# A change to a kernel

A Trainium2 kernel in raw Bass. Each change is traced through the code before it is run; then its result is given, and at the end why.

## The inputs

From the reference program:

~~~python
kernel_name = 'mk_xattn_ffn_d1_seqx_r4_57a114'
~~~

The reference program's inputs, by name, type and shape:

~~~text
x: float32 [2, 1024, 256]
ctx_1024: float32 [2, 77, 256]
mask_BxS2_if1: int32 [2, 77]
L0_xattn_W: float32 [256, 256]
L0_xattn_diagonal: float32 [256]
L0_ffn_in_proj_w: float32 [768, 256]
L0_ffn_in_proj_b: float32 [768]
L0_ffn_out_proj_w: float32 [256, 256]
L0_ffn_out_proj_b: float32 [256]
L0_ffn_ln1_g: float32 [256]
L0_ffn_ln1_b: float32 [256]
L0_ffn_ln2_g: float32 [256]
L0_ffn_ln2_b: float32 [256]
L0_ffn_wg: float32 [256, 8]
L0_ffn_w1: float32 [8, 256, 1024]
L0_ffn_b1: float32 [8, 1024]
L0_ffn_w2: float32 [8, 1024, 256]
L0_ffn_b2: float32 [8, 256]
~~~

## The kernel

This version passes the check below. Parts that the changes do not touch are left out, as marked.

~~~python
from contextlib import ExitStack
import concourse.bass as bass
from concourse import mybir
ALU = mybir.AluOpType
ACT = mybir.ActivationFunctionType
AX = mybir.AxisListType
F32 = mybir.dt.float32
BF16 = mybir.dt.bfloat16
I32 = mybir.dt.int32
P = 128
EPS = 1e-5
NEG = -10000.0
K, V, Q = 0, 1, 2
def block_kernel(nc, x, ctx_in, mask, w_x, diag, w_in, b_in, w_out, b_out, g1, be1, g2, be2,
                 wg, w1, b1, w2, b2, out, xdisp):
    L, N, D = x.shape
    S2 = ctx_in.shape[1]
    E, _, FF = w1.shape
    NJ = N // P
    T = L * NJ
    DC = D // P
    FT = FF // P
# ... lines 23 to 25 left out
    PW = L * D
# ... lines 27 to 29 left out
    TA0 = NJ - 2
    assert L == 2 and NJ == E and DC == 2 and FT == 8 and NJ % 2 == 0 and CAP == 2 * P
    with ExitStack() as ctx:
# ... lines 33 to 40 left out
        disp_lj = disp[:, :, :].rearrange("p (l j) w -> p j l w", l=L)
# ... lines 42 to 47 left out
        xres = sb("xres", [P, PW])
        h_sb = sb("h_sb", [P, 2, PW])
# ... lines 50 to 56 left out
        o_sb = sb("o_sb", [P, PW])
# ... lines 58 to 64 left out
        zn = sb("zn", [P, PW])
        zw = sb("zw", [P, PW])
# ... lines 67 to 111 left out
        WW = 2 * DC * FF
        w1_sb = slots_f[:, 0:WW].rearrange("p (b c f) -> p b c f", b=2, c=DC)
        w2_sb = slots_f[:, WW:2 * WW].rearrange("p (b t d) -> p b t d", b=2, t=FT)
# ... lines 115 to 119 left out
        rows = {n: sb(f"row_{n}", [P, D]) for n in ("bq", "bv", "bo", "g1", "be1", "g2", "be2")}
# ... lines 121 to 123 left out
        before = sb("before", [P, P], BF16)
# ... lines 125 to 129 left out
        base = x_sb
        disp_f = disp[:, :, :].rearrange("p t w -> p (t w)")
        zo, zt = disp_f[:, 0:NJ * PW], disp_f[:, NJ * PW:2 * NJ * PW]
        TA, TB, WA, WB, AC, BQ, BV, BK = [bank(n) for n in
                                          ("tpA", "tpB", "w1tA", "w1tB", "w12acc", "psQ", "psVQ", "psKV")]
        s_xl0, s_xl1, s_xlr = sem("x0_loaded"), sem("x1_loaded"), sem("xrest_loaded")
        s_wx, s_ctx, s_win, s_wo = sem("wx_loaded"), sem("ctx_loaded"), sem("win_loaded"), sem("wo_loaded")
        s_small, s_rows, s_b2 = sem("small_loaded"), sem("rows_loaded"), sem("b2_loaded")
        s_w1 = [sem("w1_loaded0"), sem("w1_loaded1")]
        s_w2 = [sem("w2_loaded0"), sem("w2_loaded1")]
# ... lines 140 to 143 left out
        s_xn, s_xnTp, s_xnT = sem("xn_ready"), sem("xnT_psum"), sem("xnT_copied")
# ... lines 145 to 147 left out
        s_h, s_hTp, s_hT, s_hd = sem("h_ready"), sem("hT_psum"), sem("hT_copied"), sem("hdiffT_ready")
        s_qp, s_kp, s_kvd, s_qv = sem("q_v_psum"), sem("k_v_diff_psum"), sem("k_v_diff_copied"), sem("q_v_biased")
        s_pd, s_pe2, s_o = sem("score_diff_ready"), sem("pair_exp_ready"), sem("o_ready")
        s_oTp, s_oT, s_prp = sem("oT_psum"), sem("oT_copied"), sem("projected_psum")
        s_r, s_y1 = sem("r_ready"), sem("y1_ready")
        s_y1Tp, s_y1T, s_lgp, s_lg = sem("y1T_psum"), sem("y1T_copied"), sem("logits_psum"), sem("logits_copied")
        s_wTp, s_wT = sem("w1T_psum"), sem("w1T_copied")
        s_w12p, s_w12, s_bp, s_b12 = sem("w12_psum"), sem("w12_copied"), sem("b12_step"), sem("b12_accumulated")
# ... lines 156 to 159 left out
        s_rs = {n: sem(f"rstd_{n}_ready") for n in "xhybz"}
# ... lines 161 to 163 left out
        s_zn, s_zw, s_based, s_bst = [sem(n) for n in ("zn_ready", "zw_ready", "base_ready", "base_stored")]
# ... lines 165 to 174 left out
        def pair(t, j):
            return t[:, bass.ds(j * PW, PW)].rearrange("p (l d) -> p l d", l=L)
        def both(t):
            return t.rearrange("p (l d) -> p l d", l=L)
        @block.sync
        def _(sp):
            for l in range(L):
                sp.dma_start(x_v[:, l, 0:1, :], x_t[:, l, 0:1, :]).then_inc(s_xl0, 16)
            sp.dma_start(w_raw[:, :, :], w_x.rearrange("(c p) d -> p c d", p=P)).then_inc(s_wx, 16)
            sp.dma_start(ctx_sb[:, :, :], ctx_in.rearrange("l s d -> s l d")).then_inc(s_ctx, 16)
            for l in range(L):
# ... lines 186 to 198 stand in the diff
            sp.wait_ge(s_zd, 16 * 4)
            sp.dma_start(b12, b2.rearrange("(a e) d -> a (e d)", a=1)).then_inc(s_b2, 16)
            out_t = out.rearrange("l (j p) d -> p l j d", p=P)
            with sp.Fori(1, NJ // 2) as i:
                for par in range(2):
                    e = i * 2 + par
                    sp.wait_ge(s_w12p, e - 1)
                    sp.dma_start(w1_sb[:, par, :, :], w1[bass.ds(e, 1)].rearrange("e (c p) f -> p (e c) f", p=P)).then_inc(s_w1[par], 16)
                    sp.wait_ge(s_b12, e - 1)
                    sp.dma_start(w2_sb[:, par, :, :], w2[bass.ds(e, 1)].rearrange("e (t p) d -> p (e t) d", p=P)).then_inc(s_w2[par], 16)
                    sp.wait_ge(s_based, e - 1)
                    sp.dma_start(out_t[:, :, bass.ds(e - 2, 1), :].rearrange("p l j d -> p (l j) d"), pair(base, e - 2)).then_inc(s_bst, 16)
            for j in range(NJ - 2, NJ):
                sp.wait_ge(s_based, j + 1)
                sp.dma_start(out_t[:, :, j], pair(base, j)).then_inc(s_bst, 16)
            sp.wait_ge(s_scat, 16 * T)
            sp.wait_ge(s_w12p, E)
            sp.wait_ge(s_b12, E)
            for e in range(E):
                sp.dma_start(slots[:, e, :, :], xe_rows[:, e]).then_inc(s_xe[e], 16)
            sp.wait_ge(s_out, 16 * 2 * E)
        @block.gpsimd
        def _(pool):
# ... lines 222 to 228 left out
            def rstd(n, j):
                pool.wait_ge(s_var[n], j + 1)
                if n == "z" and j:
                    pool.wait_ge(s_rs[n], j)
                var, dst = (mvz[:, j, :, 1], rsz[:, j, :]) if n == "z" else (mv[n][:, :, 1], rs[n][:, :])
                pool.tensor_tensor(ve[n][:, :], var, epst[:, :], ALU.add).then_inc(s_ve[n], 1)
                pool.wait_ge(s_ve[n], j + 1)
                pool.tensor_tensor(dst, ve[n][:, :], mhalf[:, :], ALU.pow).then_inc(s_rs[n], 1)
            def constants():
                pool.memset(ones[:, :], 1.0).then_inc(s_const, 1)
                pool.memset(onesb[:, :], 1.0).then_inc(s_zw, 1)
# ... lines 240 to 247 left out
            def scatter(t):
                pool.indirect_dma_start(out=xdisp, out_offset=bass.IndirectOffsetOnAxis(ap=slot[:, t:t + 1], axis=0),
                                        in_=disp[:, t, :], in_offset=None,
                                        bounds_check=E * CAP - 1, oob_is_err=False).then_inc(s_scat, 16)
            def step(j, par, cross, proj, ahead):
                if ahead:
                    rstd("x", j + 1)
# ... lines 255 to 265 stand in the diff
                    pool.tensor_tensor(disp_lj[:, bass.ds(j, 1), :, D:2 * D].rearrange("p j l d -> p (j l) d"), both(xres[:, :]),
# ... lines 267 to 272 stand in the diff
            step(0, 0, True, False, True)
            pool.wait_ge(s_setT, 3)
            pool.wait_ge(s_wT, 1)
# ... lines 276 to 292 stand in the diff
            pool.wait_ge(s_slot, 2)
            for t in range(TA0, T):
                scatter(t)
            rstd("z", 0)
            for e in range(E):
                if e + 1 < E:
                    rstd("z", e + 1)
# ... lines 300 to 308 left out
        def _(act):
# ... lines 310 to 327 left out
            def w1T_copy(j, k):
                act.wait_ge(s_wTp, j * 4 + (k + 1))
                b = (WA, WB)[k % 2]
                copy(w1T[:, 2 * k:2 * k + 2, :].rearrange("p t d -> p (t d)"), b[:, :], s_wT)
            def w12_copy(e):
                act.wait_ge(s_w12p, e + 1)
                copy(w12[:, bass.ds(e * (DC * D), DC * D)], AC[:, :], s_w12)
            def gates(n, a, b):
                act.wait_ge(s_gsh, n)
                act.activation(gex[:, a:b, :], gsh[:, a:b, :], ACT.Exp).then_inc(s_gex, 1)
            def hT_copy(j):
                act.wait_ge(s_hTp, j)
                copy(hT[:, :, :].rearrange("p c n -> p (c n)"), TA[:, :], s_hT)
            def oT_copy(j):
                act.wait_ge(s_oTp, j - 1)
                copy(oT[:, :, :].rearrange("p c n -> p (c n)"), TA[:, :], s_oT)
            def kvd_copy(j):
                act.wait_ge(s_kp, j)
                copy(kvd[:, :], BK[:, :], s_kvd)
            def pair_exp(j):
                act.wait_ge(s_pd, j)
                act.activation(pe2[:, :, :], dm[:, :, :], ACT.Exp, scale=HD ** -0.5).then_inc(s_pe2, 1)
            def y1_copies(j, par):
# ... lines 351 to 409 stand in the diff
                    c = (e * 2 + s) * D
                    last = act.activation(zo[:, c:c + D], zt[:, c:c + D], ACT.Identity, scale=rsz[:, e, s:s + 1], bias=nmr[:, e, s:s + 1])
                last.then_inc(s_zh, 1)
            for e in range(E):
                act.wait_ge(s_xeTp, e + 1)
                copy(xeT[:, e % 2, :, :].rearrange("p c n -> p (c n)"), (TA, TB)[e % 2][:, :], s_xeT)
# ... lines 416 to 420 left out
        def _(dve):
            def norm_stats(n, src, j, steps, at, rstd=True):
                for l in range(L):
                    dve.bn_stats(st[n][:, l, :], src[:, l, :]).then_inc(s_ln[n], 1)
                dve.wait_ge(s_ln[n], j * steps + (at + L))
                dve.tensor_copy(counts[:, :], st[n][:, :, 0])
                for l in range(L):
                    last = dve.bn_aggr(mv[n][:, l, :], st[n][:, l, :])
                last.then_inc(s_var[n], 1)
                if rstd:
                    dve.wait_ge(s_rs[n], j + 1)
            def normed(n, dst, src, l):
                return dve.tensor_scalar(dst, src, mv[n][:, l, 0:1], rs[n][:, l:l + 1], ALU.subtract, ALU.mult)
            def cross_in(j):
                norm_stats("x", pair(x_sb, j), j, 2, 0)
                for l in range(L):
                    last = normed("x", xn[:, l * D:(l + 1) * D], x_sb[:, bass.ds(j * PW + l * D, D)], l)
                last.then_inc(s_xn, 1)
            def scores_shift(j):
                dve.wait_ge(s_nm, 1)
                dve.wait_ge(s_scp, j + 1)
                for l in range(L):
# ... lines 443 to 449 stand in the diff
                if not isinstance(j, int) or j > 0:
                    dve.wait_ge(s_xb, j)
                dve.wait_ge(s_ln["h"], j * 3 + 1)
                for l in range(L):
# ... lines 454 to 460 stand in the diff
                    last = normed("h", h_sb[:, par, l * D:(l + 1) * D], xres[:, l * D:(l + 1) * D], l)
                last.then_inc(s_h, 1)
            def diff(j):
# ... lines 464 to 475 stand in the diff
                dve.wait_ge(s_att, base + 3)
                dve.tensor_reduce(dsc[:, :], prod[:, :].rearrange("p (g d) -> p g d", d=HD), AX.X, ALU.add).then_inc(s_att, 1)
                dve.wait_ge(s_att, base + 4)
                dve.tensor_scalar(dm[:, 0, :], dsc[:, :], 0.0, None, ALU.min).then_inc(s_att, 1)
                dve.tensor_scalar(dm[:, 1, :], dsc[:, :], -1.0, 0.0, ALU.mult, ALU.min).then_inc(s_pd, 1)
            def attention_b(j):
                base = (j - 1) * NATT
                dve.wait_ge(s_pe2, j)
                dve.tensor_tensor(psum2[:, :], pe2[:, 0, :], pe2[:, 1, :], ALU.add).then_inc(s_att, 1)
                dve.wait_ge(s_att, base + 6)
                dve.reciprocal(prec[:, :], psum2[:, :]).then_inc(s_att, 1)
                dve.wait_ge(s_att, base + 7)
                dve.tensor_tensor(pr[:, :], pe2[:, 0, :], prec[:, :], ALU.mult).then_inc(s_att, 1)
                dve.wait_ge(s_att, base + 8)
                for l in range(L):
                    dve.tensor_tensor(prod[:, l * D:(l + 1) * D].rearrange("p (h d) -> p h d", d=HD),
                                             kvd[:, D:2 * D].rearrange("p (h d) -> p h d", d=HD),
                                             pr[:, l * H:(l + 1) * H].unsqueeze(2).broadcast_to([P, H, HD]), ALU.mult).then_inc(s_att, 1)
                dve.wait_ge(s_att, base + 10)
                if not isinstance(j, int) or j > 1:
                    dve.wait_ge(s_oTp, j - 1)
                for l in range(L):
                    dve.tensor_tensor(o_sb[:, l * D:(l + 1) * D], prod[:, l * D:(l + 1) * D], v1b[:, :], ALU.add).then_inc(s_o, 1)
            def project_a(j, par):
                dve.wait_ge(s_prp, j - 1)
                dve.wait_ge(s_hb, j - 1)
                dve.tensor_tensor(r_sb[:, :], TA[:, :], hb[:, par, :], ALU.add).then_inc(s_r, 1)
                dve.wait_ge(s_r, j - 1)
                norm_stats("y", both(r_sb[:, :]), j - 2, 4, 0, False)
            def project_b(j, par):
                dve.wait_ge(s_var["y"], j - 1)
                for l in range(L):
                    dve.scalar_tensor_tensor(rg[:, l * D:(l + 1) * D], r_sb[:, l * D:(l + 1) * D], mv["y"][:, l, 0:1],
                                             rows["g1"][:, :], ALU.subtract, ALU.mult).then_inc(s_ln["y"], 1)
                dve.wait_ge(s_rs["y"], j - 1)
                dve.wait_ge(s_ln["y"], (j - 2) * 4 + 4)
                for l in range(L):
                    last = dve.scalar_tensor_tensor(y1[:, par, l * D:(l + 1) * D], rg[:, l * D:(l + 1) * D], rs["y"][:, l:l + 1],
                                                    rows["be1"][:, :], ALU.mult, ALU.add)
                last.then_inc(s_y1, 1)
                dve.wait_ge(s_y1, j - 1)
                norm_stats("b", both(y1[:, par, :]), j - 2, 2, 0, False)
            def base_norm(j, par):
                dve.wait_ge(s_rs["b"], j - 1)
                if not isinstance(j, int) or j > 2:
                    dve.wait_ge(s_zw, j - 1)
                for l in range(L):
                    last = normed("b", zn[:, l * D:(l + 1) * D], y1[:, par, l * D:(l + 1) * D], l)
                last.then_inc(s_zn, 1)
            def logits_copy(j):
# ... lines 526 to 533 stand in the diff
                    if k < 2:
                        ins = dve.tensor_scalar(acc, w2_sb[:, par, k, :], b1T[:, k, bass.ds(e, 1)], None, ALU.mult)
                    else:
                        dve.wait_ge(s_bp, e * FT + (k - 1))
                        ins = dve.scalar_tensor_tensor(acc, w2_sb[:, par, k, :], b1T[:, k, bass.ds(e, 1)], acc, ALU.mult, ALU.add)
# ... lines 539 to 567 stand in the diff
            dve.tensor_scalar(nmask[:, :, :].rearrange("p l s -> p (l s)"), mask_i[:, :], 1.0, NEG, ALU.subtract, ALU.mult).then_inc(s_nm, 1)
            dve.wait_ge(s_w12, 1)
            dve.wait_ge(s_x2, 1)
            for c in range(DC):
# ... lines 572 to 587 stand in the diff
                ins.then_inc(s_g, 1)
                dve.wait_ge(s_g, n[0])
            def choose(k, a, b):
                lg = logits[:, :, :, :].rearrange("p l j e -> p (l j) e")[:, a:b, :]
                wide = lambda t: t.unsqueeze(2).broadcast_to([P, b - a, E])
                revb = rev[:, :].unsqueeze(1).broadcast_to([P, b - a, E])
# ... lines 594 to 597 left out
                then(dve.tensor_tensor(rank[:, a:b, :], ismax[:, a:b, :], revb, ALU.mult))
                then(dve.tensor_reduce(first[:, a:b], rank[:, a:b, :], AX.X, ALU.max))
                dve.tensor_tensor(hot[:, a:b, :], revb, wide(first[:, a:b]), ALU.is_equal).then_inc(s_hot, 1)
            def route(k, a, b):
                dve.wait_ge(s_hot, k)
                dve.wait_ge(s_gex, k)
                then(dve.tensor_reduce(gsum[:, a:b], gex[:, a:b, :], AX.X, ALU.add))
                then(dve.reciprocal(disp[:, a:b, GATE], gsum[:, a:b]))
                dve.wait_ge(s_pos, k)
                if k == 1:
                    then(dve.tensor_scalar(disp[:, :, TOK], tokrow[:, :], TB[:, T * E:T * E + 1], None, ALU.add))
                then(dve.tensor_tensor(posh[:, a:b, :], TB[:, a * E:b * E].rearrange("p (t e) -> p t e", e=E), hot[:, a:b, :], ALU.mult))
                then(dve.tensor_reduce(loc[:, a:b], posh[:, a:b, :], AX.X, ALU.add))
                dve.tensor_scalar(over[:, a:b], loc[:, a:b], float(CAP), float(2 * E * CAP), ALU.is_ge, ALU.mult).then_inc(s_g, 1)
                n[0] += 1
                then(dve.scalar_tensor_tensor(slotf[:, a:b], first[:, a:b], -float(CAP), loc[:, a:b], ALU.mult, ALU.add))
                dve.scalar_tensor_tensor(slot[:, a:b], slotf[:, a:b], float(E * CAP), over[:, a:b], ALU.add, ALU.add).then_inc(s_slot, 1)
# ... lines 615 to 635 stand in the diff
                dve.tensor_tensor(b12[:, k * 512:(k + 1) * 512], b[0:1, :], b12[:, k * 512:(k + 1) * 512], ALU.add).then_inc(s_b12r, 1)
            def expert_sum(e):
                dve.wait_ge(s_yep, e + 1)
                dve.tensor_scalar(toki[:, e, :], slots[:, e, :, TOK], float(NTOK), None, ALU.add).then_inc(s_z, 1)
                for s in range(2):
                    c = (e * 2 + s) * D
                    dve.scalar_tensor_tensor(zt[:, c:c + D], (BV, BK)[e % 2][:, s * D:(s + 1) * D], slots[:, e, s, GATE:GATE + 1],
                                             slots[:, e, s, 0:D], ALU.mult, ALU.add).then_inc(s_z, 1)
# ... lines 644 to 651 left out
            def minus_mean_rstd(e):
                dve.wait_ge(s_var["z"], e + 1)
                dve.wait_ge(s_rs["z"], e + 1)
                dve.scalar_tensor_tensor(nmr[:, e, :], mvz[:, e, :, 0], -1.0, rsz[:, e, :], ALU.mult, ALU.mult).then_inc(s_nmr, 1)
            def expert_out(e):
                zs = both(zo[:, e * 2 * D:(e + 1) * 2 * D])
                dve.wait_ge(s_zh, e + 1)
                dve.tensor_tensor(zs, zs, rows["g2"][:, :].unsqueeze(1).broadcast_to([P, 2, D]), ALU.mult).then_inc(s_zg, 1)
                dve.wait_ge(s_zg, e + 1)
                dve.tensor_tensor(zs, zs, slots[:, e, :, D:2 * D], ALU.add).then_inc(s_zo, 1)
# ... lines 662 to 669 left out
        def _(pe):
# ... lines 671 to 704 left out
            pe.wait_ge(s_wT, 1)
            pe.wait_ge(s_y1T, 1)
# ... lines 707 to 709 left out
            def w1_transpose(e, k, par):
                b = (WA, WB)[k % 2]
                pe.wait_ge(s_wT, e * 4 + (k if k >= 2 else 1))
                for a in range(2):
                    for c in range(DC):
                        last = pe.transpose(b[:, a * D + c * P:a * D + (c + 1) * P], w1_sb[:, par, c, (2 * k + a) * P:(2 * k + a + 1) * P], ident[:, :])
                last.then_inc(s_wTp, 1)
            def w12_part(c, t0, t1, par):
# ... lines 718 to 725 stand in the diff
            def transposes(b, src):
                for c in range(DC):
                    for l in range(L):
                        last = pe.transpose(b[:, (c * L + l) * P:(c * L + l + 1) * P], src[:, l * D + c * P:l * D + (c + 1) * P], ident[:, :])
                return last
            def query_value(j):
                pe.wait_ge(s_hT, j)
                if not isinstance(j, int) or j > 1:
                    pe.wait_ge(s_qv, j - 1)
                for c in range(DC):
                    pe.matmul(BQ[:, 0:D], hT[:, c, 0:P], winT[:, c, Q * D:(Q + 1) * D], start=(c == 0), stop=(c == DC - 1))
                for c in range(DC):
                    last = pe.matmul(BV[:, :], hT[:, c, P:2 * P], winT[:, c, V * D:(Q + 1) * D], start=(c == 0), stop=(c == DC - 1))
                last.then_inc(s_qp, 1)
            def key_value_diff(j):
                pe.wait_ge(s_hd, j)
                if not isinstance(j, int) or j > 1:
                    pe.wait_ge(s_kvd, j - 1)
                    pe.wait_ge(s_lg, j - 1)
                for c in range(DC):
                    last = pe.matmul(BK[:, :], hdT[:, c, :], winT[:, c, K * D:(V + 1) * D], start=(c == 0), stop=(c == DC - 1))
                last.then_inc(s_kp, 1)
            def out_projection(j):
                pe.wait_ge(s_oT, j - 1)
                for l in range(L):
                    for c in range(DC):
                        last = pe.matmul(TA[:, l * D:(l + 1) * D], oT[:, c, l * P:(l + 1) * P], woT[:, c, :], start=(c == 0), stop=(c == DC - 1))
                last.then_inc(s_prp, 1)
            def y1_transposes(j, par):
                pe.wait_ge(s_y1, j - 1)
                transposes(TA, y1[:, par, :]).then_inc(s_y1Tp, 1)
            def router_logits(j):
                pe.wait_ge(s_y1T, j)
                for l in range(L):
# ... lines 760 to 821 stand in the diff
                    pe.wait_ge(s_xres, NJ * L)
                    pe.matmul(TB[:, T * E:T * E + 1], before[:, :], onesb[:, 0:1], start=True, stop=True)
                pe.matmul(TB[:, a * E:b * E], before[:, :], hot[:, a:b, :].rearrange("p t e -> p (t e)"), start=True, stop=False)
                for t in range(b - 1):
                    f = max(t + 1, a)
# ... lines 827 to 879 stand in the diff
            for k, b in enumerate((WA, WB, BV, BK)):
                pe.matmul(b[0:1, :], ones[:, 0:1], b12p[:, k * 512:(k + 1) * 512], start=True, stop=True).then_inc(s_b12p, 1)
            def slots_transposed(e):
                pe.wait_ge(s_xe[e], 16)
                for c in range(DC):
                    for s in range(2):
                        last = pe.transpose((TA, TB)[e % 2][:, (c * 2 + s) * P:(c * 2 + s + 1) * P],
# ... lines 887 to 924 left out
~~~

## The check

Each version is built for the chip and then run in the instruction-level simulator with its race detector on. The run must end, and the outputs must be finite and agree with the reference within bounds. A version can fail by a data race, a semaphore race, a deadlock, NaN or inf, wrong values, a read of memory that it has not written, or a refusal by the build. The simulator fills memory that was never written with NaN and refuses most reads of bytes that still belong to an earlier tile. The race detector takes semaphore waits and drains, with what follows from them, as order. Queue order serves between TensorE's matmuls and transposes, except in the row-tile case below; on another engine it does not order a compute instruction's write after an earlier compute instruction's read, whatever the distance. It also counts as data races, when nothing orders them, two engines on one PSUM bank and 32-partition quadrant, reads included; two matmuls from different row tiles of one tiling mode into one bank and quadrant; and two Pool instructions in which different Q7 cores both read or both write the same 16 partitions, the cores being counted from each operand's start partition. A wait on an engine's compute instruction covers its earlier compute instructions. Most reads of SBUF or PSUM bytes last written under another tensor's name are refused, padding included.

## Change 1, to the kernel above

~~~diff
--- before.py
+++ after.py
@@ -186,13 +186,14 @@
                 sp.dma_start(x_v[:, l, 1:2, :], x_t[:, l, 1:2, :]).then_inc(s_xl1, 16)
             sp.dma_start(win_raw[:, :, :], w_in.rearrange("(c p) d -> p c d", p=P)).then_inc(s_win, 16)
             sp.dma_start(wo_raw[:, :, :], w_out.rearrange("(c p) d -> p c d", p=P)).then_inc(s_wo, 16)
+            sp.dma_start(w1_sb[:, 0, :, :], w1[0].rearrange("(c p) f -> p c f", p=P)).then_inc(s_w1[0], 16)
+            sp.dma_start(w2_sb[:, 0, :, :], w2[0].rearrange("(t p) d -> p t d", p=P)).then_inc(s_w2[0], 16)
             for n, v in (("bq", b_in[0:D]), ("bv", b_in[2 * D:3 * D]), ("bo", b_out), ("g1", g1), ("be1", be1), ("g2", g2), ("be2", be2)):
                 sp.dma_start(rows[n][:, :], v.partition_broadcast(P)).then_inc(s_rows, 16)
             for l in range(L):
                 sp.dma_start(x_v[:, l, 2:NJ, :], x_t[:, l, 2:NJ, :]).then_inc(s_xlr, 16)
-            for e in range(2):
-                sp.dma_start(w1_sb[:, e, :, :], w1[e].rearrange("(c p) f -> p c f", p=P)).then_inc(s_w1[e], 16)
-                sp.dma_start(w2_sb[:, e, :, :], w2[e].rearrange("(t p) d -> p t d", p=P)).then_inc(s_w2[e], 16)
+            sp.dma_start(w1_sb[:, 1, :, :], w1[1].rearrange("(c p) f -> p c f", p=P)).then_inc(s_w1[1], 16)
+            sp.dma_start(w2_sb[:, 1, :, :], w2[1].rearrange("(t p) d -> p t d", p=P)).then_inc(s_w2[1], 16)
             sp.wait_ge(s_zero, 1)
             for q in range(4):
                 sp.dma_start(xdisp[q * CAP * 2:(q + 1) * CAP * 2].rearrange("(p r) d -> p (r d)", p=P), zero[:, :]).then_inc(s_zd, 16)
@@ -255,11 +256,6 @@
                 if proj:
                     rstd("y", j - 2)
                     rstd("b", j - 2)
-                    pool.wait_ge(s_zn, j - 1)
-                    pool.tensor_tensor(both(zw[:, :]), both(zn[:, :]), rows["g2"][:, :].unsqueeze(1).broadcast_to([P, L, D]), ALU.mult).then_inc(s_zw, 1)
-                    pool.wait_ge(s_zw, j)
-                    pool.tensor_tensor(pair(base, j - 2), both(zw[:, :]),
-                                       disp_lj[:, bass.ds(j - 2, 1), :, D:2 * D].rearrange("p j l d -> p (j l) d"), ALU.add).then_inc(s_based, 1)
                 if cross:
                     rstd("h", j)
                     pool.wait_ge(s_xres, j * L + L)
@@ -267,6 +263,12 @@
                                        rows["be2"][:, :].unsqueeze(1).broadcast_to([P, L, D]), ALU.add).then_inc(s_xb, 1)
                     pool.wait_ge(s_h, j + 1)
                     pool.tensor_tensor(both(hb[:, par, :]), both(h_sb[:, par % 2, :]), rows["bo"][:, :].unsqueeze(1).broadcast_to([P, L, D]), ALU.add).then_inc(s_hb, 1)
+                if proj:
+                    pool.wait_ge(s_zn, j - 1)
+                    pool.tensor_tensor(both(zw[:, :]), both(zn[:, :]), rows["g2"][:, :].unsqueeze(1).broadcast_to([P, L, D]), ALU.mult).then_inc(s_zw, 1)
+                    pool.wait_ge(s_zw, j)
+                    pool.tensor_tensor(pair(base, j - 2), both(zw[:, :]),
+                                       disp_lj[:, bass.ds(j - 2, 1), :, D:2 * D].rearrange("p j l d -> p (j l) d"), ALU.add).then_inc(s_based, 1)
             rstd("x", 0)
             constants()
             pool.wait_ge(s_rows, 16 * 7)
@@ -276,17 +278,19 @@
             pool.wait_ge(s_lg, 1)
             pool.wait_ge(s_y1T, 1)
             pool.memset(zero, 0.0).then_inc(s_zero, 1)
-            step(1, 1, True, False, True)
+            step(1, 1, True, False, False)
+            rstd("x", 2)
             with pool.Fori(1, NJ // 2 - 1) as i:
                 for par in range(2):
                     step(i * 2 + par, par, True, True, True)
             step(NJ - 2, 0, True, True, True)
             step(NJ - 1, 1, True, True, False)
             pool.wait_ge(s_zd, 16 * 4)
-            step(NJ, 0, False, True, False)
             pool.wait_ge(s_y1c, NJ - 2)
             pool.wait_ge(s_slot, 1)
             for t in range(TA0):
+                if t == TA0 // 2:
+                    step(NJ, 0, False, True, False)
                 scatter(t)
             step(NJ + 1, 1, False, True, False)
             pool.wait_ge(s_y1c, NJ)
@@ -351,59 +355,68 @@
                 act.wait_ge(s_y1Tp, j - 1)
                 copy(y1T[:, :, :].rearrange("p c n -> p (c n)"), TA[:, :], s_y1T)
                 copy(disp_lj[:, bass.ds(j - 2, 1), :, 0:D].rearrange("p j l d -> p (j l) d"), both(y1[:, par, :]), s_y1c)
-            def step(j, par, attn, proj):
-                if proj:
-                    w1T_copy(j - 2, 0)
-                    w1T_copy(j - 2, 1)
-                if attn:
-                    hT_copy(j)
+            def xnT_copy(j):
                 act.wait_ge(s_xnTp, j + 1)
                 copy(xnT[:, :, :].rearrange("p c n -> p (c n)"), TB[:, :], s_xnT)
-                if proj:
-                    oT_copy(j)
+            def x1T_relu(j):
                 act.wait_ge(s_x1p, j + 1)
                 act.activation(x1T[:, :, :].rearrange("p c n -> p (c n)"), TB[:, :], ACT.Relu).then_inc(s_x1, 1)
-                if attn:
-                    kvd_copy(j)
-                if proj:
-                    w1T_copy(j - 2, 2)
-                    w1T_copy(j - 2, 3)
+            def scores_exp(j):
                 act.wait_ge(s_shift, j + 1)
                 for l in range(L):
                     last = act.activation(probs[:, l, :], shifted[:, l, :], ACT.Exp, scale=-1.0,
                                           bias=nmax[:, l:l + 1], accum_out=esum[:, l:l + 1])
                 last.then_inc(s_probs, 1)
+            def probsT_copy(j):
                 act.wait_ge(s_prTp, j + 1)
                 copy(probsT[:, :], TB[0:S2, 256:512], s_prT)
-                if attn:
-                    pair_exp(j)
-                if proj:
-                    y1_copies(j, par)
-                    w12_copy(j - 2)
-            step(0, 0, False, False)
-            step(1, 1, True, False)
+            xnT_copy(0)
+            w1T_copy(0, 0)
+            x1T_relu(0)
+            w1T_copy(0, 1)
+            scores_exp(0)
+            probsT_copy(0)
+            w1T_copy(0, 2)
+            w1T_copy(0, 3)
+            xnT_copy(1)
+            x1T_relu(1)
+            hT_copy(1)
+            scores_exp(1)
+            probsT_copy(1)
+            kvd_copy(1)
+            pair_exp(1)
+            w12_copy(0)
             with act.Fori(1, NJ // 2) as i:
                 for par in range(2):
-                    step(i * 2 + par, par, True, True)
-            w1T_copy(E - 2, 0)
-            w1T_copy(E - 2, 1)
-            hT_copy(NJ)
-            oT_copy(NJ)
-            gates(1, 0, TA0)
-            w1T_copy(E - 2, 2)
-            kvd_copy(NJ)
-            w1T_copy(E - 2, 3)
-            pair_exp(NJ)
-            y1_copies(NJ, 0)
-            w12_copy(E - 2)
+                    j = i * 2 + par
+                    w1T_copy(j - 1, 0)
+                    w1T_copy(j - 1, 1)
+                    hT_copy(j)
+                    xnT_copy(j)
+                    oT_copy(j)
+                    x1T_relu(j)
+                    kvd_copy(j)
+                    w1T_copy(j - 1, 2)
+                    w1T_copy(j - 1, 3)
+                    scores_exp(j)
+                    probsT_copy(j)
+                    y1_copies(j, par)
+                    w12_copy(j - 1)
+                    pair_exp(j)
             w1T_copy(E - 1, 0)
             w1T_copy(E - 1, 1)
+            hT_copy(NJ)
+            gates(1, 0, TA0)
+            kvd_copy(NJ)
+            oT_copy(NJ)
+            w1T_copy(E - 1, 2)
+            pair_exp(NJ)
+            w1T_copy(E - 1, 3)
+            y1_copies(NJ, 0)
             oT_copy(NJ + 1)
-            w1T_copy(E - 1, 2)
-            w1T_copy(E - 1, 3)
+            w12_copy(E - 1)
             y1_copies(NJ + 1, 1)
             gates(2, TA0, T)
-            w12_copy(E - 1)
             def z_norm(e):
                 act.wait_ge(s_nmr, e + 1)
                 for s in range(2):
@@ -443,7 +456,7 @@
                     last = dve.tensor_tensor_reduce(out=shifted[:, l, :], in0=TB[:, l * S2:(l + 1) * S2], in1=nmask[:, l, :],
                                                     scale=1.0, scalar=3.0e38, op0=ALU.add, op1=ALU.min, accum_out=nmax[:, l:l + 1])
                 last.then_inc(s_shift, 1)
-            def cross_out(j, par):
+            def cross_a(j):
                 dve.wait_ge(s_probs, j + 1)
                 dve.reciprocal(rsum[:, :], esum[:, :]).then_inc(s_ln["h"], 1)
                 dve.wait_ge(s_attp, j + 1)
@@ -454,7 +467,9 @@
                     dve.scalar_tensor_tensor(xres[:, l * D:(l + 1) * D], TB[:, l * D:(l + 1) * D], rsum[:, l:l + 1],
                                              x_sb[:, bass.ds(j * PW + l * D, D)], ALU.mult, ALU.add).then_inc(s_xres, 1)
                 dve.wait_ge(s_xres, j * L + L)
-                norm_stats("h", both(xres[:, :]), j, 3, 1)
+                norm_stats("h", both(xres[:, :]), j, 3, 1, False)
+            def cross_b(j, par):
+                dve.wait_ge(s_rs["h"], j + 1)
                 if not isinstance(j, int) or j > 1:
                     dve.wait_ge(s_hb, j - 1)
                 for l in range(L):
@@ -464,12 +479,13 @@
                 dve.wait_ge(s_hT, j)
                 dve.tensor_tensor(hdT[:, :, :], hT[:, :, 0:P], hT[:, :, P:2 * P], ALU.subtract).then_inc(s_hd, 1)
             NATT = 10
-            def attention_a(j):
-                base = (j - 1) * NATT
+            def attention_bias(j):
                 dve.wait_ge(s_qp, j)
                 dve.tensor_tensor(qb[:, 0:D], BQ[:, 0:D], rows["bq"][:, :], ALU.add).then_inc(s_att, 1)
                 dve.tensor_tensor(qb[:, D:2 * D], BV[:, D:2 * D], rows["bq"][:, :], ALU.add).then_inc(s_att, 1)
                 dve.tensor_tensor(v1b[:, :], BV[:, 0:D], rows["bv"][:, :], ALU.add).then_inc(s_qv, 1)
+            def attention_a(j):
+                base = (j - 1) * NATT
                 dve.wait_ge(s_kvd, j)
                 dve.wait_ge(s_att, base + 2)
                 dve.tensor_tensor(both(prod[:, :]), both(qb[:, :]), kvd[:, 0:D].unsqueeze(1).broadcast_to([P, L, D]), ALU.mult).then_inc(s_att, 1)
@@ -526,8 +542,8 @@
                 dve.wait_ge(s_lgp, j - 1)
                 dve.tensor_copy(logits[:, :, bass.ds(j - 2, 1), :].rearrange("p l j e -> p (l j) e"),
                                 BK[:, 0:L * E].rearrange("p (l e) -> p l e", l=L)).then_inc(s_lg, 1)
-            def bias_sum(e, half, par):
-                dve.wait_ge(s_w2[par], half * 16)
+            def bias_sum(e, loaded, par):
+                dve.wait_ge(s_w2[par], loaded)
                 odd = b12p[:, bass.ds(e * D, D)]
                 for k in range(FT):
                     acc = (b12t[:, :], odd)[k % 2]
@@ -539,29 +555,22 @@
                     ins.then_inc(s_bp, 1)
                 dve.wait_ge(s_bp, e * FT + FT)
                 dve.tensor_tensor(odd, odd, b12t[:, :], ALU.add).then_inc(s_b12, 1)
-            def step(j, half, par, cross, attn, proj, ahead):
-                if attn:
-                    diff(j)
-                if ahead:
+            def step(j, loaded, par, last=False):
+                diff(j)
+                if not last:
                     dve.wait_ge(s_xnTp, j + 1)
                     cross_in(j + 1)
-                if proj:
-                    bias_sum(j - 2, half, par)
-                    project_a(j, par)
-                if cross:
-                    scores_shift(j)
-                if proj:
-                    project_b(j, par)
-                if attn:
-                    attention_a(j)
-                if proj:
-                    base_norm(j, par)
-                if cross:
-                    cross_out(j, par)
-                if attn:
-                    attention_b(j)
-                if proj:
-                    logits_copy(j)
+                bias_sum(j - 1, loaded, 1 - par)
+                project_a(j, par)
+                scores_shift(j)
+                project_b(j, par)
+                attention_bias(j)
+                cross_a(j)
+                attention_a(j)
+                cross_b(j, par)
+                attention_b(j)
+                base_norm(j, par)
+                logits_copy(j)
             dve.wait_ge(s_xl0, 16 * L)
             cross_in(0)
             dve.wait_ge(s_small, 64)
@@ -572,16 +581,29 @@
                 last = dve.tensor_scalar(x2n[:, c, :], WB[:, c * L * S2:(c + 1) * L * S2], 0.0, ndcol[:, c:c + 1], ALU.max, ALU.mult)
             last.then_inc(s_x2n, 1)
             dve.wait_ge(s_xl1, 16 * L)
-            step(0, 0, 0, True, False, False, True)
+            dve.wait_ge(s_xnTp, 1)
+            cross_in(1)
+            scores_shift(0)
+            cross_a(0)
+            cross_b(0, 0)
+            dve.wait_ge(s_rows, 16 * 7)
+            scores_shift(1)
+            diff(1)
+            dve.wait_ge(s_xlr, 16 * L)
+            dve.wait_ge(s_xnTp, 2)
+            attention_bias(1)
+            cross_a(1)
+            attention_a(1)
+            cross_b(1, 1)
+            attention_b(1)
+            cross_in(2)
             dve.wait_ge(s_dn, 1)
-            dve.wait_ge(s_rows, 16 * 7)
-            dve.wait_ge(s_xlr, 16 * L)
-            step(1, 0, 1, True, True, False, True)
+            bias_sum(0, 16, 0)
             with dve.Fori(1, NJ // 2 - 1) as i:
                 for par in range(2):
-                    step(i * 2 + par, i, par, True, True, True, True)
-            step(NJ - 2, NJ // 2 - 1, 0, True, True, True, True)
-            step(NJ - 1, NJ // 2 - 1, 1, True, True, True, False)
+                    step(i * 2 + par, i * 16 + par * 16, par)
+            step(NJ - 2, (NJ // 2 - 1) * 16, 0)
+            step(NJ - 1, NJ // 2 * 16, 1, True)
             n = [0]
             def then(ins):
                 n[0] += 1
@@ -615,21 +637,21 @@
             diff(NJ)
             dve.wait_ge(s_const, 2 + 2 + E + T)
             choose(1, 0, TA0)
+            route(1, 0, TA0)
+            attention_bias(NJ)
+            attention_a(NJ)
             project_a(NJ, 0)
-            bias_sum(E - 2, NJ // 2, 0)
+            attention_b(NJ)
             project_b(NJ, 0)
-            attention_a(NJ)
             base_norm(NJ, 0)
-            attention_b(NJ)
-            route(1, 0, TA0)
             logits_copy(NJ)
             project_a(NJ + 1, 1)
             project_b(NJ + 1, 1)
-            base_norm(NJ + 1, 1)
             logits_copy(NJ + 1)
             choose(2, TA0, T)
             route(2, TA0, T)
-            bias_sum(E - 1, NJ // 2, 1)
+            base_norm(NJ + 1, 1)
+            bias_sum(E - 1, NJ // 2 * 16, 1)
             dve.wait_ge(s_b2, 16)
             for k, b in enumerate((WA, WB, BV, BK)):
                 dve.wait_ge(s_b12p, k + 1)
@@ -718,8 +740,8 @@
                 for t in range(t0, t1):
                     last = pe.matmul(AC[:, c * D:(c + 1) * D], w1T[:, t, c * P:(c + 1) * P], w2_sb[:, par, t, :], start=(t == 0), stop=(t == FT - 1))
                 return last
-            def w12_begin(e, half, par):
-                pe.wait_ge(s_w2[par], half * 16)
+            def w12_begin(e, loaded, par):
+                pe.wait_ge(s_w2[par], loaded)
                 pe.wait_ge(s_w12, e + 1)
                 pe.wait_ge(s_wT, e * 4 + 2)
                 w12_part(0, 0, 2, par)
@@ -760,62 +782,69 @@
                     for c in range(DC):
                         last = pe.matmul(BK[:, l * E:(l + 1) * E], y1T[:, c, l * P:(l + 1) * P], wg_sb[:, c, :], start=(c == 0), stop=(c == DC - 1))
                 last.then_inc(s_lgp, 1)
-            def step(j, half, par, attn, proj):
-                if proj:
-                    pe.wait_ge(s_w1[par], half * 16)
-                    w1_transpose(j - 2, 0, par)
-                    w1_transpose(j - 2, 1, par)
-                if attn:
-                    pe.wait_ge(s_h, j)
-                    if proj:
-                        pe.wait_ge(s_y1T, j - 1)
-                    transposes(TA, h_sb[:, (par + 1) % 2, :]).then_inc(s_hTp, 1)
+            def xn_transposes(j):
                 pe.wait_ge(s_xn, j + 1)
                 if not isinstance(j, int) or j > 0:
                     pe.wait_ge(s_xres, j * L)
                 transposes(TB, xn[:, :]).then_inc(s_xnTp, 1)
-                if proj:
-                    w12_begin(j - 2, half, par)
-                    pe.wait_ge(s_o, j * L - L)
-                    pe.wait_ge(s_hT, j)
-                    transposes(TA, o_sb[:, :]).then_inc(s_oTp, 1)
-                if attn:
-                    query_value(j)
+            def x1_rep(j):
                 pe.wait_ge(s_xnT, j + 1)
                 for h in range(DC):
                     for c in range(DC):
                         last = pe.matmul(TB[:, h * L * P:(h + 1) * L * P], wT[:, c, h * P:(h + 1) * P], xnT[:, c, :], start=(c == 0), stop=(c == DC - 1))
                 last.then_inc(s_x1p, 1)
-                if attn:
-                    key_value_diff(j)
-                if proj:
-                    out_projection(j)
-                    w1_transpose(j - 2, 2, par)
-                    w1_transpose(j - 2, 3, par)
-                    w12_part(0, 2, 4, par)
+            def scores(j):
                 pe.wait_ge(s_x1, j + 1)
                 for l in range(L):
                     for c in range(DC):
                         last = pe.matmul(TB[:, l * S2:(l + 1) * S2], x1T[:, c, l * P:(l + 1) * P], x2n[:, c, l * S2:(l + 1) * S2], start=(c == 0), stop=(c == DC - 1))
                 last.then_inc(s_scp, 1)
-                if proj:
-                    pe.wait_ge(s_wT, j * 4 - 3)
-                    w12_part(0, 4, 8, par)
+            def probs_transposes(j):
                 pe.wait_ge(s_probs, j + 1)
                 for l in range(L):
                     last = pe.transpose(TB[0:S2, 256 + l * P:256 + (l + 1) * P], probs[:, l, :], ident[:, :])
                 last.then_inc(s_prTp, 1)
-                if proj:
-                    w12_part(1, 0, 4, par)
+            def attended(j):
                 pe.wait_ge(s_prT, j + 1)
                 for l in range(L):
                     last = pe.matmul(TB[:, l * D:(l + 1) * D], probsT[:, l * P:(l + 1) * P], ctx_sb[:, l, :], start=True, stop=True)
                 last.then_inc(s_attp, 1)
-                if proj:
-                    y1_transposes(j, par)
-                    w12_part(1, 4, 8, par).then_inc(s_w12p, 1)
-                    pe.wait_ge(s_kvd, j)
-                    router_logits(j)
+            def h_transposes(j, par):
+                pe.wait_ge(s_h, j)
+                if not isinstance(j, int) or j > 1:
+                    pe.wait_ge(s_y1T, j - 1)
+                transposes(TA, h_sb[:, 1 - par, :]).then_inc(s_hTp, 1)
+            def o_transposes(j, wait, count):
+                pe.wait_ge(s_o, j * L - L)
+                pe.wait_ge(wait, count)
+                transposes(TA, o_sb[:, :]).then_inc(s_oTp, 1)
+            def step(j, loaded, par):
+                e = j - 1
+                b = 1 - par
+                pe.wait_ge(s_w1[b], loaded)
+                w1_transpose(e, 0, b)
+                w1_transpose(e, 1, b)
+                h_transposes(j, par)
+                xn_transposes(j)
+                w12_begin(e, loaded, b)
+                o_transposes(j, s_hT, j)
+                query_value(j)
+                x1_rep(j)
+                key_value_diff(j)
+                out_projection(j)
+                w1_transpose(e, 2, b)
+                w1_transpose(e, 3, b)
+                w12_part(0, 2, 4, b)
+                scores(j)
+                pe.wait_ge(s_wT, e * 4 + 5)
+                w12_part(0, 4, 8, b)
+                probs_transposes(j)
+                w12_part(1, 0, 4, b)
+                attended(j)
+                y1_transposes(j, par)
+                w12_part(1, 4, 8, b).then_inc(s_w12p, 1)
+                pe.wait_ge(s_kvd, j)
+                router_logits(j)
             def places(k, a, b):
                 pe.wait_ge(s_hot, k)
                 if k == 1:
@@ -827,53 +856,60 @@
                     last = pe.matmul(TB[:, f * E:b * E].rearrange("p (t e) -> p t e", e=E), onesb[:, :],
                                      hot[:, t:t + 1, :].broadcast_to([P, b - f, E]), start=False, stop=(t == b - 2))
                 last.then_inc(s_pos, 1)
-            step(0, 0, 0, False, False)
-            step(1, 0, 1, True, False)
+            xn_transposes(0)
+            pe.wait_ge(s_w1[0], 16)
+            w1_transpose(0, 0, 0)
+            x1_rep(0)
+            w1_transpose(0, 1, 0)
+            scores(0)
+            w12_begin(0, 16, 0)
+            probs_transposes(0)
+            w1_transpose(0, 2, 0)
+            attended(0)
+            w1_transpose(0, 3, 0)
+            w12_part(0, 2, 4, 0)
+            xn_transposes(1)
+            pe.wait_ge(s_wT, 5)
+            w12_part(0, 4, 6, 0)
+            x1_rep(1)
+            w12_part(0, 6, 8, 0)
+            h_transposes(1, 1)
+            scores(1)
+            query_value(1)
+            key_value_diff(1)
+            probs_transposes(1)
+            w12_part(1, 0, 2, 0)
+            attended(1)
+            w12_part(1, 2, 8, 0).then_inc(s_w12p, 1)
             with pe.Fori(1, NJ // 2) as i:
                 for par in range(2):
-                    step(i * 2 + par, i, par, True, True)
-            pe.wait_ge(s_w1[0], NJ // 2 * 16)
-            w1_transpose(E - 2, 0, 0)
-            w1_transpose(E - 2, 1, 0)
-            pe.wait_ge(s_h, NJ)
-            pe.wait_ge(s_y1T, NJ - 1)
-            transposes(TA, h_sb[:, 1, :]).then_inc(s_hTp, 1)
-            w12_begin(E - 2, NJ // 2, 0)
-            pe.wait_ge(s_o, (NJ - 1) * L)
-            pe.wait_ge(s_hT, NJ)
-            transposes(TA, o_sb[:, :]).then_inc(s_oTp, 1)
-            w1_transpose(E - 2, 2, 0)
-            out_projection(NJ)
-            query_value(NJ)
-            key_value_diff(NJ)
-            w1_transpose(E - 2, 3, 0)
-            places(1, 0, TA0)
-            w12_part(0, 2, 4, 0)
-            pe.wait_ge(s_wT, (E - 1) * 4 + 1)
-            w12_part(0, 4, 8, 0)
-            y1_transposes(NJ, 0)
-            w12_part(1, 0, 4, 0)
-            pe.wait_ge(s_kvd, NJ)
-            router_logits(NJ)
-            w12_part(1, 4, 8, 0).then_inc(s_w12p, 1)
+                    step(i * 2 + par, i * 16 + par * 16, par)
             pe.wait_ge(s_w1[1], NJ // 2 * 16)
             w1_transpose(E - 1, 0, 1)
             w1_transpose(E - 1, 1, 1)
-            pe.wait_ge(s_o, NJ * L)
-            pe.wait_ge(s_y1T, NJ)
-            transposes(TA, o_sb[:, :]).then_inc(s_oTp, 1)
-            w12_begin(E - 1, NJ // 2, 1)
-            out_projection(NJ + 1)
+            h_transposes(NJ, 0)
+            w12_begin(E - 1, NJ // 2 * 16, 1)
+            places(1, 0, TA0)
+            query_value(NJ)
+            key_value_diff(NJ)
+            o_transposes(NJ, s_hT, NJ)
             w1_transpose(E - 1, 2, 1)
+            out_projection(NJ)
             w1_transpose(E - 1, 3, 1)
             w12_part(0, 2, 4, 1)
             pe.wait_ge(s_wT, E * 4 + 1)
             w12_part(0, 4, 8, 1)
+            y1_transposes(NJ, 0)
+            w12_part(1, 0, 2, 1)
+            pe.wait_ge(s_kvd, NJ)
+            router_logits(NJ)
+            o_transposes(NJ + 1, s_y1T, NJ)
+            w12_part(1, 2, 4, 1)
+            out_projection(NJ + 1)
+            w12_part(1, 4, 8, 1).then_inc(s_w12p, 1)
             y1_transposes(NJ + 1, 1)
-            w12_part(1, 0, 2, 1)
             pe.wait_ge(s_lg, NJ)
             router_logits(NJ + 1)
-            w12_part(1, 2, 8, 1).then_inc(s_w12p, 1)
             places(2, TA0, T)
             pe.wait_ge(s_b12, E)
             pe.wait_ge(s_lg, NJ + 1)
~~~

### Trace

1. Hunks in order.
- SP: w1[0]/w2[0] loads move ahead of `rows`; w1[1]/w2[1] stay after x. Semaphores `s_w1`, `s_w2`.
- Pool step: the `zw`/`base` pair moves behind `xb`/`hb`.
- Pool schedule: `rstd("x", 2)` goes after step(1); step(NJ) goes inside the first scatter loop.
- ACT: step split into helpers; expert index j-2 becomes j-1; `pair_exp` goes last; expert 0 goes into the prologue. Banks WA, WB, TA, TB, AC, BK.
- DVE: `cross_out` splits into `cross_a`/`cross_b`, attention_a loses its bias part, bias_sum takes j-1 and `1 - par`, and prologue and tail are reordered.
- PE: the same expert shift, a new prologue and a new tail.

2. Do expert, slot and load count agree? `step(i * 2 + par, i * 16 + par * 16, par)` with e = j-1, b = 1-par. j=2: e=1, slot 1, 16 (its first load). j=3: e=2, slot 0, 32 (second load). j=4: e=3, slot 1, 32. j=NJ-1: e=NJ-2, slot 0, NJ/2*16. The tail has E-1, slot 1, NJ/2*16. All match the SP loads.

3. Can SP fall behind and stall PE? Load e waits `s_w12p` e-1 and `s_b12` e-1, then `s_based` e-1 holds back load e+1. PE step 3 needs expert 2, whose waits are 1 and 1, met by the prologue. PE step 4 needs expert 3: `s_w12p` 2 from step 2, and `s_based` 1 from Pool step 2, fed by base_norm(2) in DVE step 2. Generally load j-1 needs `s_based` j-3, produced in Pool step j-2. No cycle. Early reuse is barred too, since load 2 needs `s_w12p` 1 and `s_b12` 1, after both waits on 16 have passed.

4. w1T and WA/WB counts. `pe.wait_ge(s_wT, 1)` shows a setup increment. Expert 0: k=0 and 1 wait 1, k=2 waits 2 (WA copied), k=3 waits 3 (WB copied). w12_begin needs tiles 0,1 at count 2; w12_part(0,2,4) follows the wait for 3; part (0,4,6) follows `pe.wait_ge(s_wT, 5)`. In a loop step `e * 4 + 5` gives the same. w1T rewriting is held by `s_wTp`, whose transposes follow the old expert's matmuls on PE. AC group c=0 ends at t=7 before c=1 starts, so no `start` clears an open group.

5. WB in the prologue: DVE reads it in `x2n`, and PE now overwrites it as early as w1_transpose(0,1). Is that read finished? PE's own x2n-related wait is in left-out lines. scores(0) reads x2n; no printed wait inside the old or new step covers that, and the old PE reached scores(0) without any further DVE result. The wait must therefore precede step(0) on PE, or lie in ACT's left-out prelude and reach PE through `s_xnT`, which x1_rep(0) awaits just before this transpose. Either order covers WB. What other setup readers WA has is not printed; its first transpose keeps the `s_wT` 1 wait.

6. Prologue deadlock. ACT: xnT 0, w1T 0/0, relu 0, w1T 0/1, exp 0, probsT 0, w1T 0/2, 0/3, xnT 1, relu 1, hT 1, exp 1. PE produces them in that order. DVE scores_shift(1) needs scores(1), before which PE awaits `s_h` 1 from cross_b(0); that is earlier on DVE, and Pool step(0) supplies rs h. key_value_diff(1) needs diff(1), which follows scores_shift(1) and hT 1. cross_in(2) needs `rstd("x", 2)`, after Pool's hb(1), after cross_b(1). It advances.

7. Loop deadlock. ACT does `w12_copy(j - 1)` before `pair_exp(j)`, so DVE attention_b(j) now depends on PE finishing w12_part(1,4,8). That follows attended(j) and y1_transposes(j), which need scores_shift, project_b and rs y. Those DVE parts precede attention_b, and Pool does y before b and h. Pool then waits `s_h` from cross_b and `s_zn` from base_norm, both supplied in that same DVE step. No loop closes.

8. New DVE split: buffers. xres is rewritten by cross_a(j+1) after cross_b(j) reads it; diff(j+1) waits `s_hT`, whose transposes waited `s_h` j+1. st h is next written after cross_b's wait on rs h; mv h, also read by cross_b(j), is next written behind that same wait in diff(j+1). rs h is rewritten by Pool only after `s_var["h"]` of j+1, later than cross_b(j). h_sb reuse keeps `s_hb` j-1. rows are first read in attention_bias(1), after the `s_rows` wait.

9. Attention counts: bias 2, prod 3, dsc 4, dm 5, psum2 6, prec 7, pr 8, prod 10, so all waits hold. v1b rewrite: in a loop step project_a(j) waits `s_prp`, behind `s_o`. In the tail attention_bias(NJ) comes before project_a(NJ), and PE's wait for `s_o` at (NJ-1)*L now follows query_value(NJ). Is v1b's last DVE read ordered? choose/route run in between, with `ins.then_inc(s_g, 1)` and `dve.wait_ge(s_g, n[0])`; a wait on a later DVE instruction covers the earlier ones. Closed.

10. Base path. base_norm(j) waits `s_zw` j-1; the onesb memset gives 1, so step j-1 has been read. Pool rewrites zw after `rstd`'s `s_ve` wait, issued behind the previous base add, which orders that read. mv b is read in base_norm before the next project_b, also in the tail.

11. Tail. places(1) writes TB after `s_xres` NJ*L, and no other TB writer comes before route(1) reads; places(2) waits `s_hot` 2, behind route(1). TA: h_transposes awaits `s_y1T` NJ-1, o_transposes(NJ) awaits `s_hT` NJ, out_projection awaits oT, y1_transposes awaits `s_y1`, o_transposes(NJ+1) awaits `s_y1T` NJ. BK: router_logits(NJ) waits `s_kvd` NJ, the next waits `s_lg` NJ. ACT's order (gates, kvd, oT, w1T 2, pair_exp, w1T 3, y1) has each producer earlier on PE and DVE.

12. Pool in the scatter loop: `s_slot` 1 comes from route(1), before project_b(NJ) wants rs y, so no cycle. Scatters t < NJ-2 read rows j < NJ-2 of l=0, which `s_y1c` NJ-2 covers; ACT's y1_copies(NJ) write j = NJ-2, outside them. base_norm(NJ+1) after route(2) still precedes bias_sum(E-1), and Pool's step(NJ+1) needs nothing later.

13. Operands: the moved operations keep their engines and memories; only counts and order change. SP's earlier loads cross no wait, so any aliasing stands as it did. What `s_dn` guards is left out; bias_sum(0) still follows it, though step 1's parts now precede it.

14. Weighing: no printed line leads to a fault. The riskiest access is the early WB write, closed by the x2n order that scores(0) already required; left-out setup readers and `s_dn` are the remaining risk. The forecast is a pass.

Verdict before the run: it passes the check (chance of passing: 80 in 100).

### Result

The version passed the check.

## Why change 1 passed

A near version deadlocked:

~~~text
DeadlockException: Deadlock detected!
simulate(): machine quiescent with 24 timeline(s) still parked — deadlock:
  core 0 I-2104: parked on SemWait { wait: SyncWait { sync_type: semaphore, id: 141, ant_name: Some("h_ready"), wait_mode: sem_ge_reg, wait_value: None, wait_reg: Some("PE_tmp_2085") }, receive_overhead_ns: 12 }
  core 0 I-213: parked on SemWait { wait: SyncWait { sync_type: semaphore, id: 175, ant_name: Some("var_x_ready"), wait_mode: sem_ge_imm, wait_value: Some(3), wait_reg: None }, receive_overhead_ns: 35 }
[cut]
~~~

From that version to this one:

~~~diff
--- before.py
+++ after.py
@@ -279,5 +279,6 @@
             pool.wait_ge(s_y1T, 1)
             pool.memset(zero, 0.0).then_inc(s_zero, 1)
-            step(1, 1, True, False, True)
+            step(1, 1, True, False, False)
+            rstd("x", 2)
             with pool.Fori(1, NJ // 2 - 1) as i:
                 for par in range(2):
~~~

A place that is easy to break, and where the near version broke, is Pool's in-order queue around step 1. Inside `step`, `if ahead: rstd("x", j + 1)` runs first, so with `ahead` true at j = 1 Pool waits `s_var["x"]` at 3 before it reaches `rstd("h", 1)` and the `hb` add. The new DVE prologue issues `cross_in(2)` only after `attention_b(1)`, behind `cross_b(1, 1)`, and `cross_b` opens with `dve.wait_ge(s_rs["h"], j + 1)`. DVE would wait for Pool's second h reciprocal root while Pool waits for DVE's third x variance: a cycle.

The near version's message shows one side directly: an instruction parked on `var_x_ready` with immediate 3, which fits Pool's `rstd("x", 2)`. Another is parked on `h_ready` with a PE register, likely the looped `h_transposes` starved of `s_h` at 2, which `cross_b(1, 1)` would give. The DVE side is not in the printed part of the message; it follows from the code.

`step(1, 1, True, False, False)` followed by `rstd("x", 2)` breaks the cycle: Pool serves h, `xb` and `hb` for j = 1 first, then x for 2, and DVE too asks for h for j = 1 before x for 2. Inside the loop `cross_in(j + 1)` still comes before `cross_a(j)`, so `ahead` stays right there. The rule is in-order issue per engine, read from the code and confirmed by the deadlock.

On a chip. No chip run of this version is shown, and a pass in the simulator leaves that open.

The trace in hindsight. The forecast was right. Step 6 decided it: it placed `rstd("x", 2)` after Pool's `hb(1)` and `cross_in(2)` after `cross_b(1)`, which is the order that the near version lacked, though it did not spell out the cycle that `ahead` would make. Step 14 says "The riskiest access is the early WB write", which nothing shown here contradicts, but its list of risks leaves out the order of the x and h `rstd` calls around step 1, where the near version broke. Step 5 rested on left-out setup lines for the `x2n` order, and step 14 kept a doubt about `s_dn`; the pass settles both for the checker. The recounted expert, slot and attention counts agree with the code.

To carry over. When a prologue is reordered on one engine, list the order in which it asks a helper engine for results and compare it with the order in which that helper's queue waits for its inputs, including calls hidden behind a flag such as `ahead`.
